# A change to a kernel

A Trainium2 kernel in raw Bass. Each change is traced through the code before it is run; then its result is given, and at the end why.

## The inputs

From the reference program:

~~~python
kernel_name = 'mk_gnn_resnorm_d4_gnn_r8_89de73'
~~~

The reference program's inputs, by name, type and shape:

~~~text
x: float32 [12500, 64]
src: int32 [200000]
dst: int32 [200000]
edge_type_33: int32 [200000]
edge_weight1: float32 [200000, 1]
L0_gnn_relation_emb: float32 [32, 64]
L1_gnn_msg_W: float32 [2, 64, 129]
L1_gnn_msg_b: float32 [2, 64]
L1_gnn_gru_Wih: float32 [2, 192, 64]
L1_gnn_gru_bih: float32 [2, 192]
L1_gnn_gru_Whh: float32 [2, 192, 64]
L1_gnn_gru_bhh: float32 [2, 192]
L2_gnn_W1_l: float32 [64, 16]
L2_gnn_b1: float32 [16]
L2_gnn_W1_r: float32 [64, 16]
L2_gnn_W2_l: float32 [16, 64]
L2_gnn_b2: float32 [64]
L2_gnn_W2_r: float32 [16, 64]
L3_gnn_W1_l: float32 [128, 64]
L3_gnn_b1: float32 [128]
L3_gnn_W1_r: float32 [128, 64]
L3_gnn_W2_l: float32 [64, 128]
L3_gnn_b2: float32 [64]
L3_gnn_W2_r: float32 [64, 128]
~~~

## The kernel

This version passes the check below. Parts that the changes do not touch are left out, as marked.

~~~python
import concourse.bass as bass
from concourse import mybir
from contextlib import ExitStack
FP32 = mybir.dt.float32
BF16 = mybir.dt.bfloat16
I32 = mybir.dt.int32
I16 = mybir.dt.int16
ALU = mybir.AluOpType
ACT = mybir.ActivationFunctionType
AX = mybir.AxisListType
P = 128
D = 64
N = 12500
NB = -(-N // P)
LAST = N - (NB - 1) * P
E = 200000
EP, EC = 125, E // 125
R = 32
G = 32
QG = G // 4
HG = G // 2
ANSWERS = 6
MIXES = 3
GROUPS = 52
TILES = GROUPS * G
assert TILES >= E // P + NB and GROUPS % 2 == 0
ITERS = GROUPS // 2
W = D + 2
TW = 100
C_EE, C_NE, C_A, C_PP = 96, 97, 98, 99
RW = D + 2
CH = 5
HC = 40
NCH = HC // CH
GITERS = EC // HC // 2
KB = 7
NITERS = NB // KB
assert NITERS * KB == NB
MIN_NORM = 1e-15
MAX_NORM = 1.0 - 0.004
ARTANH_MAX = 1.0 - 1e-7
LN_EPS = 1e-5
PASSES = 8
AHEAD = (2, 2)
SLOTS = 56
def build(nc, a, out):
    ctx = ExitStack()
    with ctx:
        def sb(name, shape, dt=FP32):
            return ctx.enter_context(nc.sbuf_tensor(name, shape, dt))
        def sem(name):
            return ctx.enter_context(nc.semaphore(name))
        payload = [nc.dram_tensor(f"payload_{k}", (TILES * P, 4), I32, kind="Internal").ap() for k in ("src", "dst")]
        block_rows = [nc.dram_tensor(f"block_rows_{k}", (1, TILES), I16, kind="Internal").ap() for k in ("src", "dst")]
        rel_rows = nc.dram_tensor("rel_rows", (GROUPS, P, G * RW), FP32, kind="Internal").ap()
        table_hyp = nc.dram_tensor("table_hyp", (NB * P, TW), FP32, kind="Internal").ap()
        table_lin = nc.dram_tensor("table_lin", (NB * P, D), FP32, kind="Internal").ap()
        x_room = sb("xs", [P, NB + 1, D])
        xs = x_room[:, 0:NB, :]
        acc = sb("acc", [P, NB + HG - 1, D])
        tab = sb("tab", [P, NB, TW])
        rows = sb("rows", [P, 2, G, TW])
        onehot = sb("onehot", [P, 2, G, P])
        head0 = sb("head0", [P, G, TW])
        rel0 = sb("rel0", [P, G, RW])
        msg = sb("msg", [P, G, D])
        type_hot = sb("type_hot", [P, 2, G, R])
        sel_t = sb("sel_t", [P, 2, 4 * P])
        pay = sb("pay", [P, 2, G, 4], I32)
        sc = sb("sc", [P, SLOTS, G])
        blocks = sb("blocks", [1, TILES], I16)
# ... lines 72 to 75 left out
        before = sb("before", [P, P], BF16)
# ... lines 77 to 83 left out
        rel = [rel0[:, :, :], flat_x[:, G * TW:G * (TW + RW)].rearrange("p (t c) -> p t c", c=RW)]
        type_t = flat_x[:, G * (TW + RW):G * (TW + RW) + QG * P].rearrange("p (q e) -> p q e", e=P)
        flat_rel = rel0[:, :, :].rearrange("p t c -> p (t c)")
        w_c1 = flat_rel[:, 0:2 * P].rearrange("p (l c) -> p l c", l=2)
# ... lines 88 to 98 left out
        flat_hot = onehot[:, :, :, :].rearrange("p a b c -> p (a b c)")
# ... lines 100 to 113 left out
        TPP = TILES // P
# ... lines 115 to 117 left out
        tile_cmp = flat_rows[:, 4900:4900 + TPP * NB].rearrange("p (t b) -> p t b", b=NB)
        flat_msg = msg[:, :, :].rearrange("p a b -> p (a b)")
        fill = flat_msg.bitcast(I32)[:, 0:G * 4].rearrange("p (t k) -> p t k", k=4)
        rel_sq = flat_msg[:, 512:512 + 4 * D].rearrange("p (a b) -> p a b", b=D)
        early = head0[:, :, :].rearrange("p t c -> p (t c)")
        key_early = early.bitcast(I32)[0:EP, 0:EC]
        type_early = early.bitcast(BF16)[0:EP, 2 * EC:3 * EC]
        key_hot = early.bitcast(BF16)[0:EP, 0:HC * P].rearrange("p (c n) -> p c n", n=P)
        none_early = early.bitcast(BF16)[0:EP, 3 * EC:4 * EC]
        hot = flat_hot
        def part(width, at=[0]):
            v = hot[:, at[0]:at[0] + KB * width].rearrange("p (b c) -> p b c", c=width)
            at[0] += KB * width
            return v
        st_us, st_xs = [part(P), part(P)], [part(D + 3), part(D + 3)]
        st_uT, st_xT, st_hT, st_g, st_o = part(P), part(P), part(P), part(256), part(D)
        st_u = st_us[0]
        HB = NB // 2
        sq_early = flat_hot[:, 4000:4000 + HB * D].rearrange("p (b d) -> p b d", d=D)
        q_in = [flat_hot[:, 4000:4000 + KB * P].rearrange("p (b c) -> p b c", c=P), st_u]
        q_turned = [flat_hot[:, 5000:5000 + KB * P].rearrange("p (b c) -> p b c", c=P), st_uT]
        pair = [ctx.enter_context(nc.psum_tensor(f"pair{i}", [P, 1024], FP32)) for i in range(4)]
        bank = [pair[i // 2][:, 512 * (i % 2):512 * (i % 2) + 512] for i in range(8)]
        ps_sel, ps_head = (bank[0], bank[2]), bank[3]
        ps_types, ps_rel = bank[0], (bank[3], bank[0])
        ps_iota = bank[1][:, 0:P]
        ps_mix = bank[1][:, P:2 * P].rearrange("p (k t) -> p k t", k=4)
        ps_weight = bank[0][:, 0:NB]
        ps_half = [p[:, :] for p in pair[2:4]]
        ps_sort_iota = bank[2][:, 3 * P:4 * P]
        ps_degree = [bank[7][:, P * k:P * k + NB] for k in range(2)]
        ps_total = [bank[0], bank[3]]
        ps_q = [(bank[4], bank[5], bank[6]), (bank[0], bank[1], bank[2])]
        tick = {k: sem(f"tick_{k}") for k in ("sp", "pool", "dve", "act", "pe")}
        arrived = sem("arrived")
        loads = sem("loads")
        consts_here = sem("consts_here")
        src_here = sem("src_here")
        edges_here = sem("edges_here")
        filled = sem("filled")
        rows_here = sem("rows_here")
        stores = sem("stores")
        cleared = sem("cleared")
        x_again = sem("x_again")
        S = {}
        for k in range(2):
            for n in ("hist_counted", "count_hot", "start_ready", "ranked", "rank_read", "staged", "hot_ready", "key_hot", "degree_read"):
                S[n, k] = sem(f"{n}_{k}")
            S["sent", k] = [sem(f"sent_{k}_{h}") for h in range(2)]
            for n in ("norms_asked", "norms_done", "q_staged", "q_transposed", "q_copied", "q_made", "q_kept"):
                S[n, k] = sem(f"{n}_{k}")
        loaded = [sem(f"loaded_{h}") for h in range(2)]
        rel_moved = [sem(f"rel_moved_{h}") for h in range(2)]
        types_made, types_turned, types_kept, rel_made, rel_kept = (
            sem(x) for x in ("types_made", "types_turned", "types_kept", "rel_made", "rel_kept"))
        hot_made, rows_free, accumulated, scattered = (sem(x) for x in ("hot_made", "rows_free", "accumulated", "scattered"))
        LOADED, HOT, FREE, ADDED, SUMMED = ITERS * 16, GROUPS * 2, GROUPS + 2, GROUPS * 2 + 2, GROUPS * 2
        for n in range(PASSES):
            S["gathered", n] = [sem(f"gathered_{n}_{h}") for h in range(2)]
            if n < 2:
                for m in ("transposed", "sel_copied", "fetched", "fetch_copied", "asked", "answered", "coefficients", "mixed"):
                    S[m, n] = sem(f"{m}_{n}")
        for n in range(3):
            for m in ("blk_staged", "blk_transposed", "blk_copied", "blk_mid", "blk_mid_kept", "blk_made", "blk_act", "blk_act2", "blk_back"):
                S[m, n + 10] = sem(f"{m}_{n}")
        block = ctx.enter_context(nc.Block())
        EPB = 5
        def over(v, w):
            return v.unsqueeze(2).to_broadcast([v.shape[0], v.shape[1], w])
        def meet(eng, k):
            eng.drain().then_inc(arrived, 1)
            eng.wait_ge(arrived, EPB * k)
        def await_reg(eng, who, s, v):
            eng.wait_ge(s, v)
            eng.sem_inc(tick[who], 1)
        def half(u):
            return slice(HG * u, HG * u + HG)
        pv = [p.rearrange("(g q t) k -> g q t k", q=P, t=G) for p in payload]
        b_next = 1
        BN = {}
# ... lines 198 to 202 left out
        def run(n):
            q = [next(slot) for _ in range(n)][0]
            return sc[:, q:q + n, :]
        NN, YY, Q4, RN, T1, T2, BB, CC, CN, NR, DN, RD = (run(n) for n in (2, 2, 4, 2, 2, 2, 2, 4, 2, 2, 2, 2))
        PA, PB, MS, EW, EO, SQ, RS = (run(n) for n in (2, 2, 2, 4, 4, 2, 2))
        OM, KC, XY, DD, DC, U1, U2, U3, A1, B1 = (run(1)[:, 0, :] for _ in range(10))
        @block.sync
        def _(sp):
# ... lines 211 to 216 left out
            sp.wait_ge(cleared, 1)
            with sp.Fori(0, GROUPS) as g:
                for k in range(2):
                    sp.dma_start(pv[k][bass.ds(g, 1)].rearrange("a q t k -> (a q) t k"), fill).then_inc(filled, 16)
            sp.wait_ge(cleared, 2)
            sp.dma_start(relT[:, :], a["relT"]).then_inc(loads, 16)
# ... lines 223 to 232 left out
            def load_rowoff(k):
                sp.dma_start(blocks[0:1, :], block_rows[k]).then_inc(rows_here, 16)
                sp.wait_ge(rows_here, 16 * (k + 1))
            def load_pay(k, i, h):
                sp.dma_start(pay[:, h, :, :],
                             pv[k][bass.ds(2 * i + h, 1)].rearrange("a q t k -> (a q) t k")).then_inc(loaded[h], 16)
            def load_rel(i, h):
                sp.dma_start(rel[h].rearrange("p t c -> p (t c)"),
                             rel_rows[bass.ds(2 * i + h, 1)].rearrange("a q c -> (a q) c")).then_inc(rel_moved[h], 16)
            def store_rel(i, h):
                await_reg(sp, "sp", rel_kept, 2 * QG * i + (QG * h + QG))
                sp.dma_start(rel_rows[bass.ds(2 * i + h, 1)].rearrange("a q c -> (a q) c"),
                             rel[h].rearrange("p t c -> p (t c)")).then_inc(rel_moved[h], 16)
            def types_pair(i, free):
                for h in range(2):
                    if free:
                        await_reg(sp, "sp", types_made, 2 * i + (h - 1))
                    load_pay(0, i, h)
                for h in range(2):
                    store_rel(i, h)
            def run_pass(m, k):
                if m < 2:
                    for h in range(2):
                        sp.wait_ge(rows_free, m * FREE + h + 1)
                        load_pay(k, 0, h)
                        load_rel(0, h)
                with sp.Fori(1 if m < 2 else 0, ITERS) as i:
                    for h in range(2):
                        await_reg(sp, "sp", rows_free, 2 * i + (m * FREE + h + 1))
                        load_pay(k, i, h)
                        if m < 2:
                            await_reg(sp, "sp", S["mixed", m], MIXES * 2 * i + MIXES * (h - 1))
                            load_rel(i, h)
                sp.wait_ge(loaded[1], (m + 2) * LOADED)
                sp.wait_ge(loaded[0], (m + 2) * LOADED)
                meet(sp, BN[f"pass{m}"])
            def store_table(dst, srcv):
                nonlocal stored
                sp.dma_start(dst.rearrange("(b p) c -> p b c", p=P), srcv).then_inc(stores, 16)
                stored += 16
                sp.wait_ge(stores, stored)
            load_rowoff(0)
            for h in range(2):
                sp.wait_ge(S["sent", 0][h], GITERS * HC * 16)
            types_pair(0, False)
            with sp.Fori(1, NITERS + 2) as i:
                types_pair(i, True)
            sp.wait_ge(S["q_kept", 0], NITERS)
            store_table(table_hyp, tab[:, :, :])
            with sp.Fori(NITERS + 2, ITERS) as i:
                types_pair(i, True)
            for h in range(2):
                sp.wait_ge(rel_moved[h], LOADED)
            meet(sp, BN["prep0"])
            run_pass(0, 0)
            sp.wait_ge(S["q_kept", 1], NITERS)
            store_table(table_hyp, tab[:, :, :])
            meet(sp, BN["hop0"])
            run_pass(1, 0)
            sp.wait_ge(cleared, 3)
            sp.dma_start(xs[:, 0:NB - 1, :], a["x"][0:(NB - 1) * P, :].rearrange("(b p) d -> p b d", p=P)).then_inc(x_again, 16)
            sp.dma_start(xs[0:LAST, NB - 1, :], a["x"][(NB - 1) * P:N, :]).then_inc(x_again, 16)
            for t in range(2):
# ... lines 296 to 341 left out
        def _(pool):
            pool.wait_ge(filled, 2 * GROUPS * 16)
            for k in range(2):
                sent = S["sent", k]
                with pool.Fori(0, GITERS) as i:
                    for h in range(2):
                        await_reg(pool, "pool", S["staged", k], 2 * i + (h + 1))
                        for c in range(HC):
                            pool.indirect_dma_start(
                                out=payload[k][:, :], out_offset=bass.IndirectOffsetOnAxis(ap=addr[:, h, c:c + 1], axis=0),
                                in_=stage[:, h, c, :], in_offset=None,
                                bounds_check=TILES * P - 1, oob_is_err=False).then_inc(sent[h], 16)
            for k in range(2):
                for h in range(2):
                    pool.wait_ge(S["sent", k][h], GITERS * HC * 16)
            meet(pool, BN["prep0"])
            def gather(m, i, h):
                table, width = (table_hyp, TW) if m < 2 else (table_lin, D)
                await_reg(pool, "pool", loaded[h], 16 * i + ((m + 1) * LOADED + 16))
                await_reg(pool, "pool", rows_free, 2 * i + (m * FREE + h + 1))
                for t in range(G):
                    pool.indirect_dma_start(
                        out=rows[:, h, t, 0:width], out_offset=None, in_=table[:, :],
                        in_offset=bass.IndirectOffsetOnAxis(ap=pay[:, h, t, 0:1], axis=0)).then_inc(S["gathered", m][h], 16)
            def mix(m, g, h):
                hd, rl = head[h][:, :, 0:D], rel[h][:, :, 0:D]
                await_reg(pool, "pool", S["coefficients", m], MIXES * g + 1)
                nc.gpsimd.tensor_tensor(rl, rl, over(EO[:, 3, :], D), ALU.mult).then_inc(S["mixed", m], 1)
                await_reg(pool, "pool", S["mixed", m], MIXES * g + 1)
                for u in range(2):
                    await_reg(pool, "pool", S["coefficients", m], MIXES * g + (u + 2))
                    nc.gpsimd.tensor_tensor(hd[:, half(u), :], hd[:, half(u), :], rl[:, half(u), :], ALU.add).then_inc(S["mixed", m], 1)
            def run_pass(m):
                if m < 2:
                    gather(m, 0, 0)
                    gather(m, 0, 1)
                    with pool.Fori(0, ITERS - 1) as i:
                        for h in range(2):
                            mix(m, 2 * i + h, h)
                            gather(m, i + 1, h)
                    mix(m, GROUPS - 2, 0)
                    mix(m, GROUPS - 1, 1)
                else:
                    with pool.Fori(0, ITERS) as i:
                        for h in range(2):
                            gather(m, i, h)
                for h in range(2):
                    pool.wait_ge(S["gathered", m][h], ITERS * G * 16)
                meet(pool, BN[f"pass{m}"])
            run_pass(0)
# ... lines 392 to 405 left out
        def _(pe):
            def count(k, hot_, h, first):
                for c in range(NCH):
                    last = nc.tensor.matmul(ps_total[k][:, 0:CH * NB], ones_bf[0:EP, :],
                                            hot_[:, h, c * CH:c * CH + CH, :].rearrange("p c b -> p (c b)"),
                                            start=first and c == 0, stop=False, skip_group_check=True)
                last.then_inc(S["hist_counted", k], 1)
            place = bank[1]
            def place_from_start(k):
                pe.wait_ge(S["start_ready", k], 1)
                nc.tensor.matmul(place[0:EP, 0:CH * NB], ident[:, 0:EP], start_f.rearrange("p c b -> p (c b)"),
                                 start=True, stop=False, skip_group_check=True)
            def rank(k, i, h):
                await_reg(pe, "pe", S["hot_ready", k], 2 * i + (h + 1))
                for c in range(NCH):
                    hot_c = hist[:, h, c * CH:c * CH + CH, :].rearrange("p c b -> p (c b)")
                    nc.tensor.matmul(place[0:EP, 0:CH * NB], before[0:EP, 0:EP], hot_c,
                                     start=False, stop=False, skip_group_check=True).then_inc(S["ranked", k], 1)
                    await_reg(pe, "pe", S["rank_read", k], (2 * i + h) * NCH + (c + 1))
                    nc.tensor.matmul(place[0:EP, 0:CH * NB], notbefore[0:EP, 0:EP], hot_c,
                                     start=False, stop=False, skip_group_check=True)
            def degrees(k, i, h, first):
                await_reg(pe, "pe", S["key_hot", k], 2 * i + (h + 1))
                for c in range(HC):
                    last = nc.tensor.matmul(ps_degree[k], key_hot[:, c, :], hist[:, h, c, :],
                                            start=first and c == 0, stop=False, skip_group_check=True)
                last.then_inc(S["degree_read", k], 1)
            def q_step(k, i):
                one, two, made = ps_q[k]
                await_reg(pe, "pe", S["q_staged", k], i + 1)
                for j in range(KB):
                    last = nc.tensor.transpose((one, two)[j // 4][0:D, (j % 4) * P:(j % 4) * P + P], q_in[k][:, j, 0:D], ident[:, :])
                last.then_inc(S["q_transposed", k], 1)
                await_reg(pe, "pe", S["q_copied", k], i + 1)
                for j in range(KB):
                    last = nc.tensor.matmul(made[:, j * R:j * R + R], q_turned[k][0:D, j, :], relT[:, :], start=True, stop=True)
                last.then_inc(S["q_made", k], 1)
            def make_q(k):
                with pe.Fori(0, NITERS) as i:
                    q_step(k, i)
            def types(i, h, first=False):
                await_reg(pe, "pe", types_made, 2 * i + (h + 1))
                if not first:
                    await_reg(pe, "pe", rel_kept, 2 * QG * i + QG * h)
                for c in range(2):
                    if c:
                        await_reg(pe, "pe", types_kept, 4 * i + (2 * h + 1))
                    for j in range(4):
                        q = 4 * c + j
                        last = nc.tensor.transpose(ps_types[:, j * P:j * P + P],
                                                   type_hot[:, h, 4 * q:4 * q + 4, :].rearrange("p a b -> p (a b)"), ident[:, :])
                    last.then_inc(types_turned, 1)
                await_reg(pe, "pe", types_kept, 4 * i + (2 * h + 2))
                for q in range(QG):
                    if q > 1:
                        await_reg(pe, "pe", rel_kept, 2 * QG * i + (QG * h + q - 1))
                    nc.tensor.matmul(ps_rel[q % 2][:, 0:4 * RW], type_t[:, q, :], relblk[:, :, :].rearrange("p a b -> p (a b)"),
                                     start=True, stop=True).then_inc(rel_made, 1)
            for h in range(2):
                pe.wait_ge(S["count_hot", 0], h + 1)
                count(0, hist, h, h == 0)
            with pe.Fori(0, GITERS - 1) as i:
                for h in range(2):
                    await_reg(pe, "pe", S["count_hot", 0], 2 * i + (h + 3))
                    count(0, hist, h, False)
            place_from_start(0)
            for h in range(2):
# ... lines 473 to 476 left out
            with pe.Fori(1, GITERS) as i:
                for h in range(2):
                    rank(0, i, h)
                    degrees(0, i, h, False)
                    await_reg(pe, "pe", S["count_hot", 1], 2 * i + (h + 1))
                    count(1, later, h, False)
            place_from_start(1)
            for h in range(2):
# ... lines 485 to 490 left out
            with pe.Fori(1, NITERS + 1) as i:
                for h in range(2):
                    rank(1, i, h)
                    degrees(1, i, h, False)
                    types(i + 1, h)
                q_step(0, i - 1)
            with pe.Fori(NITERS + 1, GITERS) as i:
                for h in range(2):
                    rank(1, i, h)
                    degrees(1, i, h, False)
                    for j in range(2):
                        types(2 * i + (h - NITERS), j)
            regs = [pe.alloc_register(f"head_block_{j}") for j in range(4)]
            sum_regs = [pe.alloc_register(f"sum_block_{j}") for j in range(HG)]
            def turn(m, g, h, q):
                if q % (QG // 2) == 0:
                    await_reg(pe, "pe", hot_made, 2 * g + (m * HOT + q // (QG // 2) + 1))
                if q > 1:
                    await_reg(pe, "pe", S["sel_copied", m], g * QG + (q - 1))
                for j in range(4):
                    last = nc.tensor.transpose(ps_sel[q % 2][:, j * P:j * P + P], onehot[:, h, 4 * q + j, :], ident[:, :])
                last.then_inc(S["transposed", m], 1)
            def fetch(m, g, h, q):
                await_reg(pe, "pe", S["fetch_copied", m], g * QG + (q + 2))
                await_reg(pe, "pe", S["sel_copied", m], g * QG + (q + 1))
                for j in range(4):
                    b = pe.snap(regs[j], min_val=0, max_val=NB - 1)
                    last = nc.tensor.matmul(ps_head[:, j * TW:j * TW + TW], sel_t[:, q % 2, j * P:j * P + P],
                                            flat_tab[:, bass.ds(b * TW, TW)], start=True, stop=True)
                last.then_inc(S["fetched", m], 1)
            def fetch_group(m, g, h):
                turn(m, g, h, 0)
                turn(m, g, h, 1)
                for q in range(QG):
                    pe.load(regs, blocks[0:1, bass.ds(g * G + 4 * q, 4)])
                    fetch(m, g, h, q)
                    if q + 2 < QG:
                        turn(m, g, h, q + 2)
            def sum_group(m, g, h):
                hyp = m < 2
                for u in range(2):
                    sums = ps_half[u]
                    pe.load(sum_regs, blocks[0:1, bass.ds(g * G + HG * u, HG)])
                    first = pe.snap(sum_regs[0], min_val=0, max_val=NB - 1)
                    await_reg(pe, "pe", accumulated, 2 * g + (m * ADDED + u + 1))
                    for c in range(2):
                        nc.tensor.matmul(sums[:, 512 * c:512 * c + 512], zeros_bf[0:1, :],
                                         ones_bf[0:1, :].unsqueeze(1).to_broadcast([1, 4, P]), start=True, stop=False,
                                         skip_group_check=True)
                    if hyp:
                        await_reg(pe, "pe", S["answered", m], ANSWERS * g + (u + 5))
                    for j in range(HG):
                        t = HG * u + j
                        mv = head[h][:, t, 0:D] if hyp else rows[:, h, t, 0:D]
                        block_ = pe.snap(sum_regs[j], min_val=0, max_val=NB - 1)
                        at = nc.s_assert_within((block_ - first) * D, 0, (HG - 1) * D, skip_runtime_bounds_check_because=
                                                "each block has a tile, so the blocks of tiles in a row differ by one at most")
                        last = nc.tensor.matmul(sums[:, bass.ds(at, D)], onehot[:, h, t, :], mv, start=False, stop=False,
                                                skip_group_check=True)
                        if m == 2:
                            nc.tensor.matmul(ps_weight[:, bass.ds(block_, 1)], onehot[:, h, t, :], rows[:, h, t, D:D + 1],
                                             start=False, stop=False, skip_group_check=True)
                    last.then_inc(scattered, 1)
            def run_pass(m):
                if m < 2:
                    fetch_group(m, 0, 0)
                    with pe.Fori(0, ITERS - 1) as i:
                        fetch_group(m, 2 * i + 1, 1)
                        sum_group(m, 2 * i, 0)
                        fetch_group(m, 2 * i + 2, 0)
                        sum_group(m, 2 * i + 1, 1)
                    fetch_group(m, GROUPS - 1, 1)
                    sum_group(m, GROUPS - 2, 0)
                    sum_group(m, GROUPS - 1, 1)
                else:
                    if m == 2:
                        nc.tensor.matmul(ps_weight, zeros_bf[0:1, :], ones_bf[0:1, 0:NB], start=True, stop=False, skip_group_check=True)
                    with pe.Fori(0, ITERS) as i:
                        for h in range(2):
                            await_reg(pe, "pe", hot_made, 4 * i + (m * HOT + 2 * h + 2))
                            await_reg(pe, "pe", S["gathered", m][h], (i + 1) * (G * 16))
                            sum_group(m, 2 * i + h, h)
                meet(pe, BN[f"pass{m}"])
            def gru(t):
# ... lines 575 to 582 left out
                def gates(step):
                    await_reg(pe, "pe", S["blk_copied", s], step + 1)
                    for j in range(KB):
                        o = bank[4 + j // 4][0:D, (j % 4) * P:(j % 4) * P + P]
                        nc.tensor.matmul(o, w_msg[:, t, :], st_uT[:, j, :], start=True, stop=False)
                        last = nc.tensor.matmul(o, w_cnt[:, t, :], st_xT[0:D + 3, j, :], start=False, stop=True)
                    last.then_inc(S["blk_mid", s], 1)
                    await_reg(pe, "pe", S["blk_mid_kept", s], step + 1)
                    for j in range(KB):
                        bk, o = bank[4 + j // 2], (j % 2) * 256
                        nc.tensor.matmul(bk[:, o:o + P], st_hT[0:D + 1, j, :], w_ih[:, t, 0:P], start=True, stop=False)
                        nc.tensor.matmul(bk[:, o:o + P], st_xT[0:D + 1, j, :], w_hh[:, t, 0:P], start=False, stop=True)
                        nc.tensor.matmul(bk[:, o + P:o + P + D], st_hT[0:D + 1, j, :], w_ih[:, t, P:3 * D], start=True, stop=True)
# ... lines 596 to 643 left out
        def _(act):
            def norms(k):
                act.wait_ge(S["norms_asked", k], 1)
                if k == 0:
                    nc.scalar.activation(relblk[:, :, D + 1], relblk[:, :, D], ACT.Sqrt)
                nc.scalar.activation(stat[:, 1, :], stat[:, 0, :], ACT.Sqrt).then_inc(S["norms_done", k], 1)
                act.wait_ge(S["norms_asked", k], 2)
                nc.scalar.activation(stat[:, 2, :], stat[:, 1, :], ACT.Tanh).then_inc(S["norms_done", k], 1)
            def q_step(k, i):
                one, two, _ = ps_q[k]
                await_reg(act, "act", S["q_transposed", k], i + 1)
                nc.scalar.copy(q_turned[k][0:D, 0:4, :], one[0:D, :].rearrange("p (b c) -> p b c", c=P))
                nc.scalar.copy(q_turned[k][0:D, 4:KB, :], two[0:D, 0:(KB - 4) * P].rearrange("p (b c) -> p b c", c=P)
                               ).then_inc(S["q_copied", k], 1)
            def make_q(k):
                with act.Fori(0, NITERS) as i:
                    q_step(k, i)
            def types(i, h, stored=True):
                for c in range(2):
                    await_reg(act, "act", types_turned, 4 * i + (2 * h + c + 1))
                    nc.scalar.copy(type_t[:, 4 * c:4 * c + 4, :], ps_types[:, :].rearrange("p (q e) -> p q e", e=P)
                                   ).then_inc(types_kept, 1)
                if stored:
                    await_reg(act, "act", rel_moved[h], 16 * i)
                for q in range(QG):
                    await_reg(act, "act", rel_made, 2 * QG * i + (QG * h + q + 1))
                    nc.scalar.copy(rel[h][:, 4 * q:4 * q + 4, :].rearrange("p a b -> p (a b)"),
                                   ps_rel[q % 2][:, 0:4 * RW]).then_inc(rel_kept, 1)
            def run_pass(m):
                if m >= 2:
                    meet(act, BN[f"pass{m}"])
                    return
                act.sem_inc(S["fetch_copied", m], 2)
                def steps(g, h):
                    def copy_sel(q):
                        await_reg(act, "act", S["transposed", m], g * QG + (q + 1))
                        nc.scalar.copy(sel_t[:, q % 2, :], ps_sel[q % 2][:, :]).then_inc(S["sel_copied", m], 1)
                    def copy_fetch(q):
                        await_reg(act, "act", S["fetched", m], g * QG + (q + 1))
                        nc.scalar.copy(head[h][:, 4 * q:4 * q + 4, :].rearrange("p a b -> p (a b)"),
                                       ps_head[:, 0:4 * TW]).then_inc(S["fetch_copied", m], 1)
                    copy_sel(0)
                    copy_sel(1)
                    for q in range(QG):
                        copy_fetch(q)
                        if q + 2 < QG:
                            copy_sel(q + 2)
                        yield
                def answer(g, h, n, o, iv, f):
                    await_reg(act, "act", S["asked", m], 4 * g + n)
                    nc.scalar.activation(o, iv, f).then_inc(S["answered", m], 1)
                def group(g, h, ahead):
                    answer(g, h, 1, T1, T1, ACT.Tanh)
                    for _ in range(AHEAD[0]):
                        next(ahead, None)
                    answer(g, h, 2, U1, U2, ACT.Sqrt)
                    for _ in range(AHEAD[1]):
                        next(ahead, None)
                    answer(g, h, 3, SQ, SQ, ACT.Sqrt)
                    answer(g, h, 4, A1, A1, ACT.Ln)
                    for _ in ahead:
                        pass
                    for u in range(2):
                        res = head[h][:, half(u), 0:D]
                        await_reg(act, "act", S["mixed", m], MIXES * g + (u + 2))
                        nc.scalar.activation(res, res, ACT.Relu).then_inc(S["answered", m], 1)
                for _ in steps(0, 0):
                    pass
                with act.Fori(0, ITERS - 1) as i:
                    group(2 * i, 0, steps(2 * i + 1, 1))
                    group(2 * i + 1, 1, steps(2 * i + 2, 0))
                group(GROUPS - 2, 0, steps(GROUPS - 1, 1))
                group(GROUPS - 1, 1, iter(()))
                meet(act, BN[f"pass{m}"])
            def root(k, c):
                act.wait_ge(S["norms_asked", k], c)
                nc.scalar.activation(stat[:, 1, :], stat[:, 0, :], ACT.Sqrt).then_inc(S["norms_done", k], 1)
# ... lines 721 to 743 left out
            def copy_turned(s, both):
                nc.scalar.copy(st_uT[:, 0:4, :], bank[0][:, :].rearrange("p (b c) -> p b c", c=P))
                last = nc.scalar.copy(st_uT[:, 4:KB, :], bank[1][:, 0:(KB - 4) * P].rearrange("p (b c) -> p b c", c=P))
                if both:
                    nc.scalar.copy(st_xT[0:D + 3, 0:4, :], bank[2][0:D + 3, :].rearrange("p (b c) -> p b c", c=P))
                    last = nc.scalar.copy(st_xT[0:D + 3, 4:KB, :], bank[3][0:D + 3, 0:(KB - 4) * P].rearrange("p (b c) -> p b c", c=P))
                last.then_inc(S["blk_copied", s], 1)
            def gru(t):
                s = 10 + t
                def turned(step):
                    await_reg(act, "act", S["blk_transposed", s], step + 1)
                    copy_turned(s, True)
# ... lines 756 to 805 left out
        def _(dve):
            V = nc.vector
            def tt(o, x, y_, op, last=True):
                r = V.tensor_tensor(o, x, y_, op)
                if last:
                    dve.drain()
                return r
            def ts(o, x, c1, op1, c2=None, op2=None):
                if op2 is None:
                    V.tensor_scalar(o, x, c1, None, op1)
                else:
                    V.tensor_scalar(o, x, c1, c2, op1, op2)
                dve.drain()
            def stt(o, x, c, y_, o1, o2):
                V.scalar_tensor_tensor(out=o, in0=x, scalar=c, in1=y_, op0=o1, op1=o2)
                dve.drain()
            def recip(o, x):
                V.reciprocal(o, x)
                dve.drain()
            def rsum(o, x):
                V.reduce_sum(o, x, axis=AX.X)
                dve.drain()
# ... lines 828 to 851 left out
            def make_hist(k, hot_, h, c0):
                V.tensor_tensor(hot_[:, h, :, :], over(keyf[k][:, bass.ds(c0, HC)], NB),
                                ps_sort_iota[0:EP, 0:NB].unsqueeze(1).to_broadcast([EP, HC, NB]), ALU.is_equal)
            def make_key(k):
                V.tensor_scalar(key_early, edges_in[:, k, :], 7, None, ALU.arith_shift_right)
                dve.drain()
                V.tensor_copy(keyf[k], key_early)
                dve.drain()
# ... lines 860 to 883 left out
            def rank(k, i, h):
                c0 = i * (2 * HC) + h * HC
                make_hist(k, hist, h, c0)
                dve.drain().then_inc(S["hot_ready", k], 1)
                await_reg(dve, "dve", S["sent", k][h], i * (HC * 16))
                V.tensor_copy(stage[0:EP, h, :, 0], edges_in[:, 1 - k, bass.ds(c0, HC)])
                V.tensor_scalar(stage[0:EP, h, :, 1], edges_in[:, k, bass.ds(c0, HC)], P - 1, None, ALU.bitwise_and)
                V.tensor_copy(stage[0:EP, h, :, 2], edges_in[:, 2, bass.ds(c0, HC)])
                V.tensor_copy(stage[0:EP, h, :, 3].bitcast(FP32), edges_in[:, 3, bass.ds(c0, HC)].bitcast(FP32))
                dve.drain()
                for c in range(NCH):
                    await_reg(dve, "dve", S["ranked", k], (2 * i + h) * NCH + (c + 1))
                    V.tensor_tensor(picked, bank[1][0:EP, 0:CH * NB].rearrange("p (c b) -> p c b", b=NB),
                                    hist[:, h, c * CH:c * CH + CH, :], ALU.mult).then_inc(S["rank_read", k], 1)
                    dve.drain()
                    rsum(posf[:, c * CH:c * CH + CH], picked)
                V.tensor_copy(posi[:, 0, :], posf)
                dve.drain()
                V.tensor_scalar(posi[:, 1, :], posi[:, 0, :], P - 1, 5, ALU.bitwise_and, ALU.logical_shift_left)
                V.tensor_scalar(posi[:, 2, :], posi[:, 0, :], 7, G - 1, ALU.arith_shift_right, ALU.bitwise_and)
                V.tensor_scalar(posi[:, 3, :], posi[:, 0, :], -(P * G), None, ALU.bitwise_and)
                dve.drain()
                V.tensor_tensor(posi[:, 1, :], posi[:, 1, :], posi[:, 2, :], ALU.bitwise_or)
                dve.drain()
                V.tensor_tensor(addr[0:EP, h, :], posi[:, 1, :], posi[:, 3, :], ALU.bitwise_or)
                dve.drain().then_inc(S["staged", k], 1)
                await_reg(dve, "dve", S["degree_read", k], 2 * i + h)
                V.tensor_tensor(key_hot, over(stage[0:EP, h, :, 1], P),
                                ps_sort_iota[0:EP, :].unsqueeze(1).to_broadcast([EP, HC, P]), ALU.is_equal)
                dve.drain().then_inc(S["key_hot", k], 1)
# ... lines 914 to 942 left out
            def squares(v, o):
                tt(big, v, v, ALU.mult)
                rsum(o, big)
            def squares_early(v, o):
                for b in range(0, NB, HB):
                    tt(sq_early, v[:, b:b + HB, :], v[:, b:b + HB, :], ALU.mult)
                    rsum(o[:, b:b + HB], sq_early)
# ... lines 950 to 963 left out
            def q_step(k, i):
                V.tensor_copy(q_in[k][:, :, 0:D], tab[:, bass.ds(i * KB, KB), 0:D])
                dve.drain().then_inc(S["q_staged", k], 1)
                await_reg(dve, "dve", S["q_made", k], i + 1)
                V.tensor_copy(tab[:, bass.ds(i * KB, KB), D:D + R], ps_q[k][2][:, 0:KB * R].rearrange("p (b c) -> p b c", c=R))
                dve.drain().then_inc(S["q_kept", k], 1)
            def make_q(k):
                with dve.Fori(0, NITERS) as i:
                    q_step(k, i)
            def types(i, h, turned=True):
                await_reg(dve, "dve", loaded[h], 16 * i + 16)
                if turned:
                    await_reg(dve, "dve", types_turned, 4 * i + 2 * (h - 1))
                V.tensor_tensor(type_hot[:, h, :, :], over(pay[:, h, :, 2], R),
                                ps_sort_iota[:, 1:R + 1].unsqueeze(1).to_broadcast([P, G, R]), ALU.is_equal)
                dve.drain().then_inc(types_made, 1)
            for h in range(2):
                dve.wait_ge(S["sent", 0][h], GITERS * HC * 16)
                rank(1, 0, h)
            dve.wait_ge(loads, 7 * 16)
            tt(rel_sq, relblk[:, :, 0:D], relblk[:, :, 0:D], ALU.mult)
            rsum(relblk[:, :, D], rel_sq)
            prepare(0, squares_early)
            for i in range(2):
                for h in range(2):
                    types(i, h, i > 0)
# ... lines 990 to 1005 left out
            def ask(m):
                dve.drain().then_inc(S["asked", m], 1)
            def answered(m, g, n):
                await_reg(dve, "dve", S["answered", m], ANSWERS * g + n)
            def both(v):
                return v.unsqueeze(1).to_broadcast([P, 2, G])
            def four(v):
                return v.unsqueeze(1).to_broadcast([P, 4, G])
            def messages(m, g, h, between, meanwhile):
# ... lines 1015 to 1018 left out
                MUL, ADD, SUB, MAX = ALU.mult, ALU.add, ALU.subtract, ALU.max
                SH, HY, RT = Q4[:, 0:2, :], Q4[:, 1:3, :], Q4[:, 2:4, :]
# ... lines 1021 to 1024 left out
                def ttl(o, x, y_, op):
                    TT(o, x, y_, op)
                    level()
# ... lines 1028 to 1161 left out
                level()
                answered(m, g, 4)
                ttl(U3, U3, A1, MUL)
                TT(EO[:, 1:4:2, :], EO[:, 1:4:2, :], both(U3), MUL)
# ... lines 1166 to 1168 left out
                TT(ps_mix[:, 1, :], EO[:, 1, :], U2, ADD)
                dve.drain().then_inc(S["coefficients", m], 1)
                for u in range(2):
                    th, tr = hd[:, half(u), 0:D], t_[:, half(u), 0:D]
                    TT(th, th, over(ps_mix[:, 0, half(u)], D), MUL)
                    TT(tr, tr, over(ps_mix[:, 1, half(u)], D), MUL)
                    level()
                    TT(th, th, tr, ADD)
                    dve.drain().then_inc(S["coefficients", m], 1)
                dve.sem_inc(rows_free, 1)
            def make_half_hot(m, i, h, u):
                if u == 0:
                    await_reg(dve, "dve", loaded[h], 16 * i + ((m + 1) * LOADED + 16))
                t = half(u)
                V.tensor_tensor(onehot[:, h, t, :], over(pay[:, h, t, 1], P),
                                ps_iota.unsqueeze(1).to_broadcast([P, HG, P]), ALU.is_equal)
                V.tensor_tensor(type_hot[:, h, t, :], over(pay[:, h, t, 2], R),
                                ps_iota[:, 1:R + 1].unsqueeze(1).to_broadcast([P, HG, R]), ALU.is_equal)
                dve.drain().then_inc(hot_made, 1)
            def make_hot(m, i, h):
                await_reg(dve, "dve", loaded[h], 16 * i + ((m + 1) * LOADED + 16))
                V.tensor_tensor(onehot[:, h, :, :], over(pay[:, h, :, 1], P),
                                ps_iota.unsqueeze(1).to_broadcast([P, G, P]), ALU.is_equal)
                if m == 2:
                    V.tensor_copy(rows[:, h, :, D], pay[:, h, :, 3].bitcast(FP32))
                dve.drain().then_inc(hot_made, 2)
            def sum_made(m, g, u):
                await_reg(dve, "dve", scattered, 2 * g + (m * SUMMED + u + 1))
            def add_half(m, g, u):
                dve.load(reg, blocks[0:1, bass.ds(g * G + HG * u, 1)])
                at = bass.ds(dve.snap(reg, min_val=0, max_val=NB - 1) * D, HG * D)
                V.tensor_tensor(flat_acc[:, at], flat_acc[:, at], ps_half[u], ALU.add)
                dve.drain().then_inc(accumulated, 1)
            def add_sums(m, g):
                for u in range(2):
                    sum_made(m, g, u)
                    add_half(m, g, u)
            def hyp_group(m, i, h, between, meanwhile):
                await_reg(dve, "dve", S["gathered", m][h], (i + 1) * (G * 16))
                await_reg(dve, "dve", S["fetch_copied", m], (2 * i + h) * QG + (QG + 2))
                await_reg(dve, "dve", rel_moved[h], 16 * i + ((m + 1) * LOADED + 16))
                messages(m, 2 * i + h, h, between, meanwhile)
            def run_pass(m):
                V.tensor_copy(ps_iota, iota[:, :])
                V.memset(acc[:, :, :], 0.0)
                dve.drain()
                dve.sem_inc(rows_free, 2)
                dve.sem_inc(accumulated, 2)
                if m < 2:
                    def turnover(i, h, u):
                        sum_made(m, 2 * i + h, u)
                        make_half_hot(m, i + 1, h, u)
                        add_half(m, 2 * i + h, u)
                    def add_only(g, u):
                        sum_made(m, g, u)
                        add_half(m, g, u)
                    for u in range(2):
                        make_half_hot(m, 0, 0, u)
                    hyp_group(m, 0, 0, lambda: make_half_hot(m, 0, 1, 0), lambda: make_half_hot(m, 0, 1, 1))
                    with dve.Fori(0, ITERS - 1) as i:
                        hyp_group(m, i, 1, lambda: turnover(i, 0, 0), lambda: turnover(i, 0, 1))
                        hyp_group(m, i + 1, 0, lambda: turnover(i, 1, 0), lambda: turnover(i, 1, 1))
                    hyp_group(m, ITERS - 1, 1, lambda: add_only(GROUPS - 2, 0), lambda: add_only(GROUPS - 2, 1))
                    add_sums(m, GROUPS - 1)
                else:
                    with dve.Fori(0, ITERS) as i:
                        for h in range(2):
                            make_hot(m, i, h)
                            await_reg(dve, "dve", S["gathered", m][h], (i + 1) * (G * 16))
                            add_sums(m, 2 * i + h)
                            dve.sem_inc(rows_free, 1)
                meet(dve, BN[f"pass{m}"])
# ... lines 1241 to 1358 left out
def kernel(**inputs):
# ... lines 1360 to 1374 left out
    x["iota"] = _np.tile(_np.arange(P, dtype=_np.float32), (P, 1))
# ... lines 1376 to 1378 left out
    for name, v in x.items():
        v = _np.ascontiguousarray(v)
        arrays[f"in_{name}"] = v
        aps[name] = nc.dram_tensor(f"in_{name}", v.shape, _mybir.dt.from_np(v.dtype), kind="ExternalInput").ap()
    out = nc.dram_tensor("out_0", (N, D), _mybir.dt.float32, kind="ExternalOutput").ap()
# ... lines 1384 to 1387 left out
~~~

## The check

Each version is built for the chip and then run in the instruction-level simulator with its race detector on. The run must end, and the outputs must be finite and agree with the reference within bounds. A version can fail by a data race, a semaphore race, a deadlock, NaN or inf, wrong values, a read of memory that it has not written, or a refusal by the build. The simulator fills memory that was never written with NaN and refuses most reads of bytes that still belong to an earlier tile.

## Change 1, to the kernel above

~~~diff
--- before.py
+++ after.py
@@ -53,6 +53,7 @@
         payload = [nc.dram_tensor(f"payload_{k}", (TILES * P, 4), I32, kind="Internal").ap() for k in ("src", "dst")]
         block_rows = [nc.dram_tensor(f"block_rows_{k}", (1, TILES), I16, kind="Internal").ap() for k in ("src", "dst")]
         rel_rows = nc.dram_tensor("rel_rows", (GROUPS, P, G * RW), FP32, kind="Internal").ap()
+        head_hots = nc.dram_tensor("head_hots", (2 * GROUPS, P, HG * P), FP32, kind="Internal").ap()
         table_hyp = nc.dram_tensor("table_hyp", (NB * P, TW), FP32, kind="Internal").ap()
         table_lin = nc.dram_tensor("table_lin", (NB * P, D), FP32, kind="Internal").ap()
         x_room = sb("xs", [P, NB + 1, D])
@@ -132,6 +133,7 @@
         st_us, st_xs = [part(P), part(P)], [part(D + 3), part(D + 3)]
         st_uT, st_xT, st_hT, st_g, st_o = part(P), part(P), part(P), part(256), part(D)
         st_u = st_us[0]
+        hot_half = [flat_msg[:, 0:HG * P], flat_hot[:, 5900:5900 + HG * P]]
         HB = NB // 2
         sq_early = flat_hot[:, 4000:4000 + HB * D].rearrange("p (b d) -> p b d", d=D)
         q_in = [flat_hot[:, 4000:4000 + KB * P].rearrange("p (b c) -> p b c", c=P), st_u]
@@ -168,6 +170,7 @@
                 S[n, k] = sem(f"{n}_{k}")
         loaded = [sem(f"loaded_{h}") for h in range(2)]
         rel_moved = [sem(f"rel_moved_{h}") for h in range(2)]
+        hot_moved = [sem(f"hot_moved_{u}") for u in range(2)]
         types_made, types_turned, types_kept, rel_made, rel_kept = (
             sem(x) for x in ("types_made", "types_turned", "types_kept", "rel_made", "rel_kept"))
         hot_made, rows_free, accumulated, scattered = (sem(x) for x in ("hot_made", "rows_free", "accumulated", "scattered"))
@@ -243,11 +246,22 @@
                 await_reg(sp, "sp", rel_kept, 2 * QG * i + (QG * h + QG))
                 sp.dma_start(rel_rows[bass.ds(2 * i + h, 1)].rearrange("a q c -> (a q) c"),
                              rel[h].rearrange("p t c -> p (t c)")).then_inc(rel_moved[h], 16)
+            def store_hot(i, h, u):
+                await_reg(sp, "sp", types_made, 6 * i + (3 * h + u + 2))
+                sp.dma_start(head_hots[bass.ds(4 * i + (2 * h + u), 1)].rearrange("a q c -> (a q) c"), hot_half[u]).then_inc(hot_moved[u], 16)
+            def load_hot(m, i, h, u, free):
+                if free:
+                    await_reg(sp, "sp", scattered, 4 * i + (m * SUMMED + 2 * h + u - 3))
+                sp.dma_start(onehot[:, h, half(u), :].rearrange("p t n -> p (t n)"),
+                             head_hots[bass.ds(4 * i + (2 * h + u), 1)].rearrange("a q c -> (a q) c")).then_inc(hot_moved[u], 16)
             def types_pair(i, free):
                 for h in range(2):
                     if free:
-                        await_reg(sp, "sp", types_made, 2 * i + (h - 1))
+                        await_reg(sp, "sp", types_made, 6 * i + 3 * (h - 1))
                     load_pay(0, i, h)
+                for h in range(2):
+                    for u in range(2):
+                        store_hot(i, h, u)
                 for h in range(2):
                     store_rel(i, h)
             def run_pass(m, k):
@@ -256,6 +270,8 @@
                         sp.wait_ge(rows_free, m * FREE + h + 1)
                         load_pay(k, 0, h)
                         load_rel(0, h)
+                        for u in range(2):
+                            load_hot(m, 0, h, u, False)
                 with sp.Fori(1 if m < 2 else 0, ITERS) as i:
                     for h in range(2):
                         await_reg(sp, "sp", rows_free, 2 * i + (m * FREE + h + 1))
@@ -263,6 +279,8 @@
                         if m < 2:
                             await_reg(sp, "sp", S["mixed", m], MIXES * 2 * i + MIXES * (h - 1))
                             load_rel(i, h)
+                            for u in range(2):
+                                load_hot(m, i, h, u, True)
                 sp.wait_ge(loaded[1], (m + 2) * LOADED)
                 sp.wait_ge(loaded[0], (m + 2) * LOADED)
                 meet(sp, BN[f"pass{m}"])
@@ -283,6 +301,7 @@
                 types_pair(i, True)
             for h in range(2):
                 sp.wait_ge(rel_moved[h], LOADED)
+                sp.wait_ge(hot_moved[h], GROUPS * 16)
             meet(sp, BN["prep0"])
             run_pass(0, 0)
             sp.wait_ge(S["q_kept", 1], NITERS)
@@ -444,7 +463,7 @@
                 with pe.Fori(0, NITERS) as i:
                     q_step(k, i)
             def types(i, h, first=False):
-                await_reg(pe, "pe", types_made, 2 * i + (h + 1))
+                await_reg(pe, "pe", types_made, 6 * i + (3 * h + 1))
                 if not first:
                     await_reg(pe, "pe", rel_kept, 2 * QG * i + QG * h)
                 for c in range(2):
@@ -504,7 +523,7 @@
             sum_regs = [pe.alloc_register(f"sum_block_{j}") for j in range(HG)]
             def turn(m, g, h, q):
                 if q % (QG // 2) == 0:
-                    await_reg(pe, "pe", hot_made, 2 * g + (m * HOT + q // (QG // 2) + 1))
+                    await_reg(pe, "pe", hot_moved[q // (QG // 2)], 16 * g + ((m + 1) * GROUPS * 16 + 16))
                 if q > 1:
                     await_reg(pe, "pe", S["sel_copied", m], g * QG + (q - 1))
                 for j in range(4):
@@ -977,6 +996,11 @@
                 V.tensor_tensor(type_hot[:, h, :, :], over(pay[:, h, :, 2], R),
                                 ps_sort_iota[:, 1:R + 1].unsqueeze(1).to_broadcast([P, G, R]), ALU.is_equal)
                 dve.drain().then_inc(types_made, 1)
+                for u in range(2):
+                    await_reg(dve, "dve", hot_moved[u], 32 * i + 16 * h)
+                    V.tensor_tensor(hot_half[u].rearrange("p (t n) -> p t n", n=P), over(pay[:, h, half(u), 1], P),
+                                    ps_sort_iota.unsqueeze(1).to_broadcast([P, HG, P]), ALU.is_equal)
+                    dve.drain().then_inc(types_made, 1)
             for h in range(2):
                 dve.wait_ge(S["sent", 0][h], GITERS * HC * 16)
                 rank(1, 0, h)
@@ -1180,8 +1204,6 @@
                 if u == 0:
                     await_reg(dve, "dve", loaded[h], 16 * i + ((m + 1) * LOADED + 16))
                 t = half(u)
-                V.tensor_tensor(onehot[:, h, t, :], over(pay[:, h, t, 1], P),
-                                ps_iota.unsqueeze(1).to_broadcast([P, HG, P]), ALU.is_equal)
                 V.tensor_tensor(type_hot[:, h, t, :], over(pay[:, h, t, 2], R),
                                 ps_iota[:, 1:R + 1].unsqueeze(1).to_broadcast([P, HG, R]), ALU.is_equal)
                 dve.drain().then_inc(hot_made, 1)
~~~

### Trace

1. Hunks in order.
 - New DRAM `head_hots` (104, 128, 2048) FP32.
 - `hot_half`: `flat_msg[:, 0:2048]` and `flat_hot[:, 5900:7948]`.
 - Semaphores `hot_moved[u]`, two of them, indexed by half.
 - SP: `store_hot`, `load_hot`, a new threshold in `types_pair`, four stores per pair, loads in the `run_pass` prologue and loop, and a final wait for `GROUPS * 16`.
 - PE: `types` waits for `6 * i + (3 * h + 1)`; `turn` waits on `hot_moved` instead of `hot_made`.
 - DVE: `types` adds two compares into `hot_half`; `make_half_hot` no longer writes `onehot`.

2. Shapes and legality. HG * P = 2048 columns. `msg` holds 32 * 64 = 2048, and `flat_hot` holds 2 * 32 * 128 = 8192, so 7948 fits. The new compare reads `pay` from SBUF and `ps_sort_iota` from PSUM, one PSUM tensor input, which the Trainium skill allows for VectorE. The output is in SBUF. The DMAs touch only DRAM and SBUF. No SBUF is added. The printed semaphores come to roughly 125, under the 256 on the core, of which some are reserved.

3. Overlaps of `hot_half`. In `msg`, `fill` is read by DMAs counted on `filled`; Pool waits for all of them before the scatters, and DVE waits on `sent` before `types`. `rel_sq` lies in 512:768 and is consumed by a drained DVE `rsum` before `types`. In `flat_hot`, `sq_early` reaches 7136 but `prepare(0, squares_early)` precedes the first `types` on DVE. `q_in[0]` is 4000:4896 and `q_turned[0]` 5000:5896, both below 5900. The places of `hist`, `stage` and `picked` are left out, so columns up to 7948 cannot be fully cleared; no printed line puts live data there.

4. `types_made` counts. With g = 2i + h, each group now adds three. PE waits 3g + 1, the type one-hot. `store_hot` waits 3g + u + 2: for g=0, 2 and 3; for g=51, 155 and 156 of 156. `load_pay` waits 6i + 3(h − 1) = 3(g − 2) + 3, all reads of `pay[:, h]` by group g − 2. The counts agree.

5. Can `hot_half[u]` be rewritten while its store runs? DVE waits `hot_moved[u]` at 32i + 16h = 16g. For g=1 that is 16, the full count of store 0. Store g needs `types_made` of group g, which DVE gives only after that wait, so one store per semaphore is in flight. The final value is 832, and SP waits for it before `meet(sp, BN["prep0"])`, so every DRAM store lands before a load.

6. Could prep deadlock? DVE in `types(i, 1)` needs the store of (i, 0). SP has already issued both `load_pay` of pair i, and next in its order is `store_hot(i, 0, u)`, which needs only DVE's earlier increments. `store_rel` comes after all four stores. No cycle appears in printed lines; DVE's interleaving in the omitted lines is not checked.

7. Content. Passes 0 and 1 both call `run_pass(m, 0)` on SP, so `payload[0]`, from which `types` built the hots, is the right one. DRAM index 4i + 2h + u is used on both sides.

8. The removed compare in `make_half_hot` carried the write of `onehot`, ordered by `sum_made` in `turnover`. The new writer is SP's load, waiting `scattered` at 4i + m*104 + 2h + u − 3 = 2(g − 2) + u + 1. For g=2, u=0 that is 1: group 0, half 0 summed; its earlier transposes precede it on PE. For g=51, u=1 it is 100, reached by group 49. `hot_made` still rises two per group, so pass 2's thresholds hold. `sum_group` reads `onehot` after both halves' waits in `turn`.

9. Now the wait in `turn`: `hot_moved[q // (QG // 2)]` at `16 * g + ((m + 1) * GROUPS * 16 + 16)`. Pass 0, group 0: 848 = 832 + 16. Question: which loads can supply these sixteen? The SP prologue, for h=0 then h=1, waits `rows_free` at `m * FREE + h + 1`. DVE does `dve.sem_inc(rows_free, 2)` at once, so both waits pass together. Then `load_hot(m, 0, h, u, False)` runs for h=0 and h=1, with no `scattered` wait and no `hot_moved` wait between. Hence group 0's and group 1's loads of the same half u are both in flight on `hot_moved[u]`.

10. Does anything order them? SP's waits between the two loads concern `rows_free` only. Both are on one HWDGE queue, but the Trainium skill's DMA page states that completion is not FIFO per issuing engine, and that with two DMAs sharing one semaphore a wait for the first can pass on the second's early engine completions. It calls for one semaphore per in-flight slot. So 848 can be made of, say, 10 from group 0 and 6 from group 1, while part of `onehot[:, 0, half(0), :]` still holds prep data. PE's transposes would then read bytes whose write is not ordered. By contrast `loaded[h]` and `rel_moved[h]` are indexed by h, so these two prologue transfers use different counters there.

11. Does the same happen in the loop? The load of g waits for the sum of g − 2. On PE, `sum_group(g − 2)` follows `fetch_group(g − 1)`, which waited for the load of g − 1. So in steady state just one load per half is in flight: for g=2, load 1 has landed. The fault is limited to the prologue, and recurs in pass 1 with base 1664.

12. Deadlock in the hop passes: `fetch_group(2)` follows `sum_group(0)` on PE, and the load of 2 needs only that sum. That sum needs group 0's answers and, from DVE, `accumulated` seeded with 2. For a middle g, SP's load of pay g precedes its `load_hot` wait, so DVE's `turnover` is fed. No cycle.

13. Weighing. Counts, DRAM ordering and rewriting protection hold. The prologue leaves two same-semaphore loads unordered, and PE's wait for 848 can be met by increments of either. It is present on every run of pass 0, whereas stale data depends on timing. The forecast is a semaphore race at the first `turn` of pass 0; the data race on `onehot` is its consequence. The remaining doubt is whether the detector treats one SP queue as ordered, and the hidden layout of `flat_hot`.

Verdict before the run: it fails with a semaphore race (chance of passing: 13 in 100).

### Result

The version failed with a semaphore race.

~~~text
SemaphoreRace: PE (I-5142) waits for semaphore $155 hot_moved_0 >= 848, which can be met by SP (I-307) (incremented it to 848) and also by SP (I-312) (incremented it to 864): on hardware the wait may pass after either.
~~~

## Trying a fix

Steps 9 and 10 found this fault. PE (I-5142) is group 0's first `turn` of pass 0, waiting for 848 on `hot_moved_0`; SP (I-307) and SP (I-312) are the half 0 prologue loads of groups 0 and 1, reaching 848 and 864.

~~~diff
--- before.py
+++ after.py
@@ -272,4 +272,6 @@
                         load_rel(0, h)
                         for u in range(2):
+                            if h:
+                                sp.wait_ge(hot_moved[u], (m + 1) * GROUPS * 16 + 16)
                             load_hot(m, 0, h, u, False)
                 with sp.Fori(1 if m < 2 else 0, ITERS) as i:
~~~

Group 1's increments now come after all sixteen of group 0 on either half, in pass 0 (848) and pass 1 (1680). Group 0's loads wait for nothing that PE does, so the new wait should not deadlock. From group 2 on, `scattered` already orders each load after the wait for the previous one. No count or space changes. What remains is a second fault hidden behind this one, likely in the left-out `flat_hot` layout or later passes. Chance of passing: 85 in 100.

The patched version passed the check.

The run confirms that the two SP waits per prologue close the race in passes 0 and 1 with the rest of the change in place; the patched version was not run on a chip. The patch cures the fault. It gives up the overlap of group 0's and group 1's loads of the same half in each of the two prologues. The printed code shows no other place to mend: the loop's loads already stand behind `scattered`.

## Why change 1 failed

The deciding rule is in the Trainium skill's DMA page: completion is not FIFO per issuing engine, and two DMAs in flight on one semaphore can fill each other's counts. Before the change, DVE wrote `onehot` itself and added to `hot_made` on its drain, so no two DMAs shared that count. A chip could be harmed: PE could transpose a partly loaded `onehot`. This was not run.

The trace in hindsight. The forecast before the run was right. Steps 9 and 10 decided it. One phrase of step 12 is too strong: it says the load of 2 needs only the sum of group 0, but in SP's order that load also stands behind the waits on `rows_free` (3) and `mixed` (3). DVE's work on group 0 and Pool's mix of group 0 meet those, so step 12's "No cycle" still holds. The recount agrees on 832, on 156 of 156 for `types_made`, on 100 for `scattered` at g=51, and on 1664 as pass 1's base. Steps 3 and 6 rested on left-out lines (the layout inside `flat_hot`, DVE's interleaving). The result settles one doubt of step 13: for these two loads' increments of one semaphore, the detector does not take one SP queue as completion order. The patched version leaves `hot_half` where it was and passes, so the overlap doubt of step 3 and the interleaving doubt of step 6 are closed for the simulator only. The failing version gave no report on pass 1, so the recurrence named in step 11 rests on the code.

To carry over. When a change moves buffers by DMA, look, in the prologue as well as in the loop, for two DMAs that add to one semaphore where the second is ordered neither after the first one's increments nor after the wait that counts them. A wait for the first one's total can then be met by the second, even when both leave the same queue. The order may come from a wait on another semaphore, as it does from `scattered` in this loop.
